# A change to a kernel

A Trainium2 kernel in raw Bass. Each change is traced through the code before it is run; then its result is given, and at the end why.

## The inputs

From the reference program:

~~~python
kernel_name = 'mk_adaln_d1_jaxref_r4_08cac4'
~~~

The reference program's inputs, by name, type and shape:

~~~text
L0_attn_X: float32 [2, 2048, 512]
L0_attn_S_n: float32 [2, 512]
L0_attn_W_Q: float32 [512, 512]
L0_attn_hh_b: float32 [512]
L0_attn_gn_weight: float32 [512]
L0_attn_gn_bias: float32 [512]
L0_ffn_lut: float32 [16]
L0_ffn_gate_idx: int32 [1376, 512]
L0_ffn_up_idx: int32 [1376, 512]
L0_ffn_down_idx: int32 [512, 1376]
L0_c: float32 [2, 512]
L0_wmod: float32 [512, 3072]
~~~

## The kernel

This version passes the check below. Parts that the changes do not touch are left out, as marked.

~~~python
from contextlib import ExitStack, contextmanager
import numpy as np
import concourse.bass as bass
from concourse import mybir
F32 = mybir.dt.float32
F16 = mybir.dt.float16
I32 = mybir.dt.int32
ALU = mybir.AluOpType
ACT = mybir.ActivationFunctionType
AX = mybir.AxisListType.X
RMAX = bass.bass_isa.ReduceOp.max
P = 128
BATCH, T, C = 2, 2048, 512
BLK = 512
A = BLK // P
K = C // P
NB = T // BLK
F = 1376
J = -(-F // P)
F_LAST = F - (J - 1) * P
GRP, GSZ = 32, 16
ROPE = 64
S = 2
G = BATCH * NB // S
LUT = 16
EPS = 1e-5
RSQRT_SEED = float(0x5F3759DF)
EXP1 = float(1 << 23)
SA, CA, GA, SB, CB, GB = range(6)
# ... lines 30 to 35 stand in the diff
        self.eng, self.sem, self.base, self.n = eng, sem, 0, 0
    def step(self, ins):
        ins.then_inc(self.sem, 1)
        self.n += 1
        self.eng.wait_ge(self.sem, self.base + self.n)
    @contextmanager
    def loop(self, first, end, per):
        start = self.base + self.n
        with self.eng.Fori(first, end) as i:
            self.base, self.n = start + (i - first) * per, 0
            yield i
            assert self.n == per, self.n
        self.base, self.n = start + (end - first) * per, 0
def reach(eng, sem, value):
    if not isinstance(value, int) or value > 0:
        eng.wait_ge(sem, value)
def build(nc, x, wq, hh_b, gn_w, gn_b, lut, idx, c_t, wmod, cos, sin, out):
    x2_dram = nc.dram_tensor("x2_dram", (BATCH, NB, P, A * C), F32, kind="Internal").ap()
# ... lines 54 to 57 left out
    with ExitStack() as ctx:
        def sb(name, shape, dt):
            return ctx.enter_context(nc.sbuf_tensor(name, shape, dt))
        def sem(name):
            return ctx.enter_context(nc.semaphore(name))
        w_all = sb("w_all", [P, 2 * 3 * J * BLK], F16)
        W = [w_all[:, h * 3 * J * BLK:(h + 1) * 3 * J * BLK] for h in range(2)]
        MOD_AT = (0, 8, NCH, 16, NCH + 16, NCH + 24)
        DIAG_AT = 24
        mod_w = [w_all[:, at * BLK:at * BLK + 2 * K * C].bitcast(F32).rearrange("p (k n) -> p k n", k=K)
                 for at in MOD_AT]
        diag = w_all[:, DIAG_AT * BLK:DIAG_AT * BLK + 2 * LUT * P].rearrange("p (h v n) -> p h v n", h=2, v=LUT)
        hid = [sb(f"hid{h}", [P, J * S * BLK], F16) for h in range(2)]
# ... lines 71 to 75 left out
        R = [sb(f"R{i}", [P, A * C], F32) for i in range(2)]
# ... lines 77 to 79 left out
        WQ = [sb(f"WQ{h}", [P, K, C], F16) for h in range(2)]
# ... lines 81 to 83 left out
        gaB = sb("gaB", [P, BATCH, C], F32)
# ... lines 85 to 87 left out
        vec = sb("vec", [P, 5, K, BATCH], F32)
# ... lines 89 to 91 left out
        lutS = sb("lutS", [P, LUT], F32)
        lutH = sb("lutH", [P, 2, LUT], F32)
        lut16 = sb("lut16", [P, LUT], F16)
        lutD = sb("lutD", [P, LUT // 2], F32)
# ... lines 96 to 98 left out
        gs = sb("gs", [P, 4, A * GRP], F32)
        col = sb("col", [P, 16], F32)
        hd = sb("hd", [P, S, BLK], F32)
        ps = ctx.enter_context(nc.psum_tensor("ps", [P, 8 * BLK], F32))
        def bank(i):
            return ps[:, i * BLK:(i + 1) * BLK]
        GU, TB, QY = (0, 1, 2, 3), (4, 5), (6, 7)
# ... lines 106 to 108 left out
        idx_sum = [part(hid[i][:, LUT * BLK:(LUT + 2) * BLK].bitcast(I32), 0) for i in range(2)]
        idx16 = [part(hid[i], LUT + 2) for i in range(2)]
        idx_sel = [h32[:, i].bitcast(I32) for i in range(2)]
        bit = [sq[:, i].bitcast(I32) for i in range(2)]
        mask = [xa[:, i].bitcast(I32) for i in range(3)]
        pairs = [[part(work, g) for g in range(8)], [part(R[g // 4], g % 4) for g in range(8)]]
        (c_wqmax, c_wqall, c_sq, c_isq, c_s, c_is, c_sh, c_kappa, c_kappa2, c_e, c_tmp) = \
            (col[:, i:i + 1] for i in range(11))
        x_in = sem("x_in"); x_in_h = sem("x_in_h"); rows_in = [sem("rows_in0"), sem("rows_in1")]
        wq_in = sem("wq_in"); const_in = sem("const_in"); rope_in = sem("rope_in")
        mod_in = [sem(f"mod_in{s}") for s in range(6)]
        idx_in = [sem("idx_in0"), sem("idx_in1")]
        x2_out = sem("x2_out"); y_out = [sem("y_out0"), sem("y_out1")]
        id_zero = sem("id_zero"); id_ready = sem("id_ready"); wq_all = sem("wq_all")
        dstep = sem("dstep")
        silu_c = sem("silu_c"); vec_mm = sem("vec_mm"); row_mm = sem("row_mm")
        vec_ready = sem("vec_ready"); row_ready = sem("row_ready")
        wq_max = sem("wq_max"); wq_ready = sem("wq_ready"); scales_ready = sem("scales_ready")
        ln_stats = sem("ln_stats"); xn_ready = sem("xn_ready"); xt_ready = sem("xt_ready")
        h32_ready = sem("h32_ready"); hi_ready = sem("hi_ready"); lo_ready = sem("lo_ready")
        q_ready = sem("q_ready"); q_taken = sem("q_taken"); pre_tanh = sem("pre_tanh"); tanh_ready = sem("tanh_ready")
# ... lines 130 to 142 stand in the diff
        R_D = [4, 5, 10, 11, 12, 13, 14, 15]
        @block.sync
        def _(sp):
            def load_x(src, m, tile=xa):
                reach(sp, xt_ready, K * m if tile is xa else 0)
                sp.dma_start(tile[:], src).then_inc(x_in if tile is xa else x_in_h, 16)
            def load_idx(w, par):
                if isinstance(w, int) and w < SUMMED:
                    reach(sp, idx16_ready, w - 1)
                    dest = idx_sum[par]
                else:
                    reach(sp, idx_used, w - 1 - SUMMED)
                    dest = idx_sel[par]
                sp.dma_start(dest, idx[w] if isinstance(w, int) else idx[bass.ds(w, 1)].squeeze(0)) \
                  .then_inc(idx_in[par], 16)
# ... lines 158 to 164 left out
            sp.dma_start(lutS[:], lut.partition_broadcast(P)).then_inc(const_in, 16)
# ... lines 166 to 172 left out
            for s in (SA, CA, GA):
                sp.dma_start(mod_w[s], mod_v[s]).then_inc(mod_in[s], 16)
# ... lines 175 to 177 left out
            for s in (SB, CB, GB):
                sp.dma_start(mod_w[s], mod_v[s]).then_inc(mod_in[s], 16)
# ... lines 180 to 223 left out
            for g in range(G):
                if g == 0:
                    sp.wait_ge(w_built, NCH)
                    load_ffn_block(S)
                if g == 1:
# ... lines 229 to 242 left out
                    sp.wait_ge(x2_out, 16 * BATCH * NB)
# ... lines 244 to 247 left out
            for r in range(2):
                sp.wait_ge(y_out[r], 16 * A * BATCH * NB // 2)
        @block.gpsimd
        def _(pool):
# ... lines 252 to 254 left out
                                    pattern=[[-1, P]], channel_multiplier=1).then_inc(id_ready, 1)
            pool.wait_ge(wq_max, 1)
            nc.gpsimd.partition_all_reduce(c_wqall, c_wqmax, P, RMAX).then_inc(wq_all, 1)
            def split_lo(m, hi, lo):
                for k in range(K):
                    pool.wait_ge(hi_ready, K * m + k + 1)
                    nc.gpsimd.tensor_tensor(lo[:, k], h32[:, k % 2], hi[:, k], ALU.subtract).then_inc(lo_ready, 1)
            def half_idx(w, par):
# ... lines 263 to 268 stand in the diff
                nc.gpsimd.tensor_tensor(lo, pairs[par][0], hi, ALU.subtract).then_inc(w_built, 1)
            pool.wait_ge(wq_ready, 1)
            half_idx(0, 0)
            half_idx(1, 1)
            split_lo(0, hq[0], hq[1])
            half_idx(2, 0)
            for q in range(NB - 1):
                w = AHEAD * q + AHEAD // 2
                half_idx(w + 1, 1)
                half_idx(w + 2, 0)
                split_lo(q + 1, hq[0], hq[1])
                half_idx(w + 3, 1)
                half_idx(w + 4, 0)
            for w in range(SUMMED - 5, SUMMED):
# ... lines 283 to 292 stand in the diff
                    with pool.Fori(LN_A[NB] + 1, LN_A[2 * NB - 1] + 1) as m:
                        split_lo(m, hq[0], hq[1])
                if g + 1 < G:
                    for s in range(S):
                        split_lo(LN_B[(g + 1) * S + s], h2[0][:, s], h2[1][:, s])
        @block.scalar
        def _(act):
            def norm(m, x_=xa):
                act.wait_ge(ln_stats, m + 1)
                for a in range(A):
                    ins = nc.scalar.activation(x_[:, a], x_[:, a], ACT.Identity,
                                               bias=ls[:, 3, a:a + 1], scale=ls[:, 2, a:a + 1])
                ins.then_inc(xn_ready, 1)
            def affine(m, scale, shift, b, dest, dest_free, banks=TB):
                for k2 in range(0, K, 2):
                    for k in (k2, k2 + 1):
                        act.wait_ge(xt_ready, K * m + k + 1)
                        reach(act, lo_ready, K * m + max(k - 1, 0))
                        nc.scalar.activation(h32[:, k % 2], bank(banks[k % len(banks)]), ACT.Identity,
                                             bias=vec[:, shift, k, b:b + 1], scale=vec[:, scale, k, b:b + 1]) \
# ... lines 313 to 318 left out
            def tanh(n, a):
                act.wait_ge(pre_tanh, A * n + a + 1)
                nc.scalar.activation(H[:, a], H[:, a], ACT.Tanh, scale=c_isq).then_inc(tanh_ready, 1)
            def square(n, a):
                act.wait_ge(centered, A * n + a + 1)
                reach(act, sq_summed, A * n + max(a - 1, 0))
                nc.scalar.activation(sq[:, a % 2], H[:, a], ACT.Square).then_inc(squared, 1)
            def silu(g, j, s):
                u = (g * J + j) * S + s
                act.wait_ge(gu_ready, u + 1)
                reach(act, hd_ready, u - 1)
                nc.scalar.activation(sg[:, s], bank(GU[2 * s]), ACT.Silu, scale=c_is).then_inc(silu_ready, 1)
            def hid_hi(g, j, s):
                u = (g * J + j) * S + s
                act.wait_ge(hd_ready, u + 1)
                nc.scalar.activation(hid[0][:, bass.ds((j * S + s) * BLK, BLK)], hd[:, s], ACT.Copy) \
                  .then_inc(hid_hi_ready, 1)
            def summed_out(w, par):
                act.wait_ge(w_sum, w + 1)
                nc.scalar.activation(w_all.rearrange("p (h n) -> p h n", h=2)[:, :, bass.ds(w * BLK, BLK)],
                                     ps[:, 2 * par * BLK:(2 * par + 2) * BLK].rearrange("p (h n) -> p h n", h=2),
                                     ACT.Copy).then_inc(w_built, 1)
# ... lines 341 to 347 stand in the diff
            act.wait_ge(const_in, 80)
            nc.scalar.activation(cT[:], cT[:], ACT.Silu).then_inc(silu_c, 1)
            act.wait_ge(vec_ready, 1)
            norm(0)
# ... lines 352 to 368 stand in the diff
                attn_block(q, False)
            attn_block(NB - 1, True)
            w = AHEAD * NB
            summed_out(w, 0)
            act.wait_ge(vec_ready, 2)
            norm(LN_B[0])
            affine(LN_B[0], CB, SB, 0, h2[0][:, 0], lambda: None)
            summed_out(w + 1, 1)
            norm(LN_B[1], H)
# ... lines 378 to 401 stand in the diff
                        silu(g, j, s)
                        hid_hi(g, j, s)
            for g in range(G):
                if g == 1:
                    norm(LN_A[NB])
                    gate_units(g, 0, 1)
                    affine(LN_A[NB], CA, SA, 1, hq[0], lambda: None)
                    gate_units(g, 1, 2)
                    def attn_unit_silu(q, i):
                        silu(g, 2 + 2 * q + i // S, i % S)
                    def attn_unit_hi(q, i):
# ... lines 413 to 422 stand in the diff
                        attn_unit_hi(q, 0); attn_unit_hi(q, 1)
                        for i in range(2, 2 * S):
                            attn_unit_silu(q, i); attn_unit_hi(q, i)
                    with act.Fori(0, NB - 1) as q:
                        attn_block(q, False)
                    attn_block(NB - 1, True)
                    gate_units(g, 2 + 2 * NB, J)
                if g > 1:
                    gate_units(g, 0, J)
                if g + 1 < G:
                    for s in range(S):
                        blk = (g + 1) * S + s
                        norm(LN_B[blk])
                        affine(LN_B[blk], CB, SB, blk // NB, h2[0][:, s], lambda: None, GU)
        @block.vector
        def _(dve):
            steps = Steps(dve, dstep)
            step = steps.step
            v = nc.vector
            def alone():
                v.memset(col[:, 15:16], 0.0)
# ... lines 444 to 450 left out
            def stats(m, x_=xa):
# ... lines 452 to 456 left out
                for a in range(A):
                    ins = v.bn_stats(st[:, a], x_[:, a])
                step(ins)
                alone()
                for a in range(A):
                    ins = v.bn_aggr(mv[:, a], st[:, a])
# ... lines 463 to 468 left out
            def rope_relu(n, q, a):
                reach(dve, pre_tanh, A * n + a)
                dve.wait_ge(q_ready, A * n + a + 1)
                Q = bank(QY[a % 2])
                half = ROPE // 2
                at = (q * A + a) * half
                cs, sn = cosT[:, bass.ds(at, half)], sinT[:, bass.ds(at, half)]
                Qr = Q[:, 0:ROPE].rearrange("p (i e) -> p e i", e=2)
                rot2 = gs2[:, 0:ROPE].rearrange("p (i e) -> p e i", e=2)
                tmp2 = gs2[:, ROPE:2 * ROPE].rearrange("p (i e) -> p e i", e=2)
                for e in range(2):
                    v.tensor_tensor(rot2[:, e], Qr[:, e], cs, ALU.mult)
                v.tensor_tensor(tmp2[:, 0], Qr[:, 1], sn, ALU.mult)
                step(v.tensor_tensor(tmp2[:, 1], Qr[:, 0], sn, ALU.mult))
                v.tensor_tensor(rot2[:, 0], rot2[:, 0], tmp2[:, 0], ALU.subtract)
                step(v.tensor_tensor(rot2[:, 1], rot2[:, 1], tmp2[:, 1], ALU.add))
                v.scalar_tensor_tensor(H[:, a, ROPE:], Q[:, ROPE:], 0.0, hhS[:, ROPE:], ALU.max, ALU.add) \
                 .then_inc(q_taken, 1)
                v.scalar_tensor_tensor(H[:, a, 0:ROPE], gs2[:, 0:ROPE], 0.0, hhS[:, 0:ROPE],
                                       ALU.max, ALU.add).then_inc(pre_tanh, 1)
            def center(n, a):
                dve.wait_ge(tanh_ready, A * n + a + 1)
                Hg = H[:, a].rearrange("p (g e) -> p g e", e=GSZ)
                sums = gs[:, 0, a * GRP:(a + 1) * GRP]
                step(v.tensor_reduce(sums, Hg, axis=AX, op=ALU.add))
                step(v.tensor_scalar(sums, sums, 1.0 / GSZ, None, ALU.mult))
                v.tensor_tensor(Hg, Hg, sums.unsqueeze(2).broadcast_to((P, GRP, GSZ)), ALU.subtract) \
                 .then_inc(centered, 1)
            def sum_squares(n, a):
                dve.wait_ge(squared, A * n + a + 1)
                v.tensor_reduce(gs[:, 1, a * GRP:(a + 1) * GRP], sq[:, a % 2].rearrange("p (g e) -> p g e", e=GSZ),
                                axis=AX, op=ALU.add).then_inc(sq_summed, 1)
# ... lines 501 to 510 left out
            def rows_ready(n, b, r, loads):
                dve.wait_ge(rows_in[r], 16 * loads)
                for k in range(K):
                    Rk = R[r][:, k * C:(k + 1) * C]
                    ins = v.scalar_tensor_tensor(Rk, gaB[:, b], gnb[:, k:k + 1], Rk, ALU.mult, ALU.add)
                step(ins)
            def residual(n, r):
                for k in range(K):
                    Rk = R[r][:, k * C:(k + 1) * C]
                    dve.wait_ge(gt_ready, K * n + k + 1)
                    v.scalar_tensor_tensor(Rk, bank(TB[k % 2]), gnw[:, k:k + 1], Rk, ALU.mult, ALU.add) \
                     .then_inc(x2_ready, 1)
            def masks(w, par):
                reach(dve, w_sum, w - 1)
                dve.wait_ge(idx16_ready, w + 1)
                for v_ in range(LUT):
                    ins = v.tensor_scalar(onehot[par][v_], idx16[par], float(v_), None, ALU.is_equal)
                ins.then_inc(onehot_ready, 1)
            def low_bit(w, par):
                dve.wait_ge(idx_in[par], 8 * (w - par) + 16)
                v.tensor_scalar(bit[par], idx_sel[par], 1, None, ALU.bitwise_and).then_inc(bit_ready, 1)
            def build_chunk(w, par, more=True):
                for i in range(3):
                    ins = v.tensor_scalar(mask[i], idx_sel[par], 2 << i, None, ALU.bitwise_and)
                ins.then_inc(idx_used, 1)
                if more:
# ... lines 537 to 542 stand in the diff
                    for at in range(0, 8, 2 * span):
                        ins = v.copy_predicated(g[at], mask[level], g[at + span])
                    step(ins)
                v.tensor_scalar(W[0][:, bass.ds(w * BLK, BLK)], g[0], 1.0, None, ALU.mult).then_inc(w_hi, 1)
            def hidden(g, j, s):
                u = (g * J + j) * S + s
                reach(dve, hid_ready, u - 1)
                dve.wait_ge(silu_ready, u + 1)
                v.scalar_tensor_tensor(hd[:, s], bank(GU[2 * s + 1]), c_kappa, sg[:, s], ALU.mult, ALU.mult) \
                 .then_inc(hd_ready, 1)
            def hid_lo(g, j, s):
                u = (g * J + j) * S + s
                dve.wait_ge(hid_hi_ready, u + 1)
                at = bass.ds((j * S + s) * BLK, BLK)
                v.tensor_tensor(hid[1][:, at], hd[:, s], hid[0][:, at], ALU.subtract).then_inc(hid_ready, 1)
            def down_out(g, s, q, b, par):
# ... lines 559 to 561 left out
                step(v.scalar_tensor_tensor(hd[:, par], bank(QY[par]), c_kappa2, gbB[:, b], ALU.mult, ALU.mult))
                Rq = R[r][:, bass.ds(q * C, C)]
                v.tensor_tensor(Rq, hd[:, par], Rq, ALU.add).then_inc(o_ready, 1)
# ... lines 565 to 588 left out
            step(v.tensor_scalar(lut16[:], lutS[:], 1.0, None, ALU.mult))
            step(v.tensor_scalar(lutH[:, 0], lut16[:], 1.0, None, ALU.mult))
            step(v.tensor_tensor(lutH[:, 1], lutS[:], lutH[:, 0], ALU.subtract))
            dve.wait_ge(id_ready, 1)
            for h in range(2):
                for v_ in range(LUT):
                    ins = v.tensor_scalar(diag[:, h, v_], ident[:], lutH[:, h, v_:v_ + 1], None, ALU.mult)
            ins.then_inc(diag_ready, 1)
            wq_f32 = hid[0][:, 0:2 * K * C].bitcast(F32)
            wq_s = hid[1][:, 0:2 * K * C].bitcast(F32)
# ... lines 599 to 601 left out
            stats(0)
            dve.wait_ge(wq_all, 1)
            exponent(c_e, c_wqall, 60, 186)
            field(c_sq, c_e, -1, 264)
            field(c_isq, c_sq, -1, 254)
            v.tensor_scalar(hhS[:], hhS[:], c_sq, None, ALU.mult)
            step(v.tensor_scalar(wq_s, wq_f32, c_sq, None, ALU.mult))
            step(v.tensor_scalar(WQ[0].rearrange("p k n -> p (k n)"), wq_s, 1.0, None, ALU.mult))
# ... lines 610 to 615 stand in the diff
                step(v.tensor_scalar(tmp2, tmp2, 0.25, None, ALU.max))
# ... lines 617 to 656 stand in the diff
                dve.wait_ge(row_mm, BATCH + b + 1)
                step(gate_of(gbB[:, b], bank(GU[2 + b]), hd[:, 0], hd[:, 1]))
            masks(AHEAD * NB + 1, 1)
            stats(LN_B[0])
# ... lines 661 to 687 stand in the diff
            ins.then_inc(w_built, 1)
            def gate_units(g, first, end):
                with steps.loop(first, end, 0) as j:
                    for s in range(S):
                        hidden(g, j, s)
                        hid_lo(g, j, s)
            for g in range(G):
                b = g * S // NB
# ... lines 696 to 719 stand in the diff
                if g > 1:
                    gate_units(g, 0, J)
                for s in range(S):
                    blk, nxt = g * S + s, (g + 1) * S + s
                    if g + 1 < G:
                        stats(LN_B[nxt])
                    dve.wait_ge(rows_in[R_D[blk] % 2], 16 * (R_D[blk] // 2 + 1))
                    with steps.loop(0, A // 2, 2) as i:
                        for par in range(2):
                            down_out(g, s, 2 * i + par, b, par)
        @block.tensor
        def _(pe):
            def transpose_x(m, a_blocks, x_=xa, banks=TB):
                pe.wait_ge(xn_ready, m + 1)
                for k in range(K):
                    if k == 0:
                        reach(pe, h32_ready, K * m)
                        reach(pe, x2_ready, K * a_blocks)
                    if k >= len(banks):
                        pe.wait_ge(h32_ready, K * m + k - 1)
                    for a in range(A):
                        ins = nc.tensor.transpose(bank(banks[k % len(banks)])[:, a * P:(a + 1) * P],
                                                  x_[:, a, k * P:(k + 1) * P], ident[:])
                    ins.then_inc(xt_ready, 1)
            def project(n, m, y_before):
                pe.wait_ge(lo_ready, K * (m + 1))
                reach(pe, o_ready, y_before)
                for a in range(A):
                    reach(pe, q_taken, A * n + max(a - 1, 0))
                    for k in range(K):
                        for i, (wp, hp) in enumerate(SPLIT):
                            ins = nc.tensor.matmul(bank(QY[a % 2]), hq[hp][:, k, a * P:(a + 1) * P], WQ[wp][:, k],
                                                   start=(k == 0 and i == 0), stop=(k == K - 1 and i == 2))
                    ins.then_inc(q_ready, 1)
            def transpose_g(n, m):
                pe.wait_ge(g_ready, n + 1)
                pe.wait_ge(h32_ready, K * (m + 1))
                for k in range(K):
                    if k >= 2:
                        pe.wait_ge(x2_ready, K * n + k - 1)
                    for a in range(A):
                        ins = nc.tensor.transpose(bank(TB[k % 2])[:, a * P:(a + 1) * P],
                                                  H[:, a, k * P:(k + 1) * P], ident[:])
                    ins.then_inc(gt_ready, 1)
            def sum_chunk(w, par, first=False):
                pe.wait_ge(onehot_ready, w + 1)
                reach(pe, w_built, w if first else w - 1)
                for h in range(2):
                    for v_ in range(LUT):
                        ins = nc.tensor.matmul(bank(GU[2 * par + h]), diag[:, h, v_], onehot[par][v_],
                                               start=v_ == 0, stop=v_ == LUT - 1)
                ins.then_inc(w_sum, 1)
            def gate_up(g, j, s):
                u = (g * J + j) * S + s
                reach(pe, hd_ready, u - 1)
                for t in range(2):
                    for k in range(K):
                        for i, (wp, hp) in enumerate(SPLIT):
                            at = (2 * j + t) * BLK + k * P
                            ins = nc.tensor.matmul(bank(GU[2 * s + t]), W[wp][:, bass.ds(at, P)], h2[hp][:, s, k],
                                                   start=(k == 0 and i == 0), stop=(k == K - 1 and i == 2))
                ins.then_inc(gu_ready, 1)
            def down(g, s, q, par, first=False):
                d = (g * S + s) * A + q
                reach(pe, o_ready, d - 1 if g or s or par else d)
                for j in range(J):
                    if first and j == J - 1:
                        pe.wait_ge(hid_ready, (g + 1) * J * S - S + s + 1)
                    for i, (wp, hp) in enumerate(SPLIT):
                        at = (j * S + s) * BLK + q * P
                        w_at = (2 * J + j) * BLK
# ... lines 791 to 803 stand in the diff
                pe.wait_ge(mod_in[s], 16)
                for b in range(BATCH):
                    for k in range(K):
                        ins = nc.tensor.matmul(bank(GU[first + b]), cT[:, k, b:b + 1].broadcast_to((P, P)),
                                               mod_w[s][:, k], start=k == 0, stop=k == K - 1)
# ... lines 809 to 839 stand in the diff
            transpose_x(LN_B[0], NB)
            sum_chunk(w + 1, 1)
            sum_chunk(w + 2, 0)
            transpose_x(LN_B[1], NB, H)
            sum_chunk(w + 3, 1)
            pe.wait_ge(w_built, SUMMED)
            for g in range(G):
                if g == 0:
                    for s in range(S):
                        pe.wait_ge(lo_ready, K * (LN_B[s] + 1))
                        gate_up(g, 0, s)
                    with pe.Fori(1, J) as j:
                        pe.wait_ge(w_built, 2 * j + 2)
                        for s in range(S):
                            gate_up(g, j, s)
                    pe.wait_ge(w_built, NCH + 1)
                else:
                    pe.wait_ge(lo_ready, K * (LN_B[S * g + 1] + 1))
                if g == 1:
                    for s in range(S):
                        gate_up(g, 0, s)
                    transpose_x(LN_A[NB], NB)
                    for s in range(S):
                        gate_up(g, 1, s)
                    def attn_block(q, last):
                        n, m = NB + q, LN_A[NB] + q
                        project(n, m, A * S * g)
                        gate_up(g, 2 + 2 * q, 0)
                        gate_up(g, 2 + 2 * q, 1)
# ... lines 869 to 876 stand in the diff
                    for s in range(S):
                        gate_up(g, J - 1, s)
                if g > 1:
                    with pe.Fori(0, J) as j:
                        for s in range(S):
                            gate_up(g, j, s)
                pe.wait_ge(hid_ready, (g + 1) * J * S - S)
                for s in range(S):
                    down(g, s, 0, 0, True)
                    down(g, s, 1, 1)
                    if g + 1 < G:
                        pe.wait_ge(hd_ready, (g + 1) * J * S)
                        transpose_x(LN_B[(g + 1) * S + s], NB if g < 1 else 2 * NB, banks=GU)
# ... lines 890 to 892 left out
def chunks(gate_idx, up_idx, down_idx):
    def padded(a):
        return np.concatenate([a, np.zeros((J * P - F,) + a.shape[1:], a.dtype)])
# ... lines 896 to 898 left out
    gate_up = np.stack([by_channel(gate_idx), by_channel(up_idx)], axis=1).reshape(2 * J, P, BLK)
# ... lines 900 to 923 left out
~~~

## The check

Each version is built for the chip and then run in the instruction-level simulator with its race detector on. The run must end, and the outputs must be finite and agree with the reference within bounds. A version can fail by a data race, a semaphore race, a deadlock, NaN or inf, wrong values, a read of memory that it has not written, or a refusal by the build. The simulator fills memory that was never written with NaN and refuses most reads of bytes that still belong to an earlier tile. The race detector takes semaphore waits and drains, with what follows from them, as order. Queue order serves between TensorE's matmuls and transposes, except in the row-tile case below; on another engine it does not order a compute instruction's write after an earlier compute instruction's read, whatever the distance. It also counts as data races, when nothing orders them, two engines on one PSUM bank and 32-partition quadrant, reads included; two matmuls from different row tiles of one tiling mode into one bank and quadrant; and two Pool instructions in which different Q7 cores both read or both write the same 16 partitions, the cores being counted from each operand's start partition. A wait on an engine's compute instruction covers its earlier compute instructions. Most reads of SBUF or PSUM bytes last written under another tensor's name are refused, padding included.

## Change 1, to the kernel above

~~~diff
--- before.py
+++ after.py
@@ -30,6 +30,7 @@
 NCH = 3 * J
 AHEAD = 4
 SUMMED = AHEAD * NB + 4
+POOL_PAIRS = 2
 SPLIT = ((0, 0), (0, 1), (1, 0))
 class Steps:
     def __init__(self, eng, sem):
@@ -130,13 +131,12 @@
         centered = sem("centered"); squared = sem("squared"); sq_summed = sem("sq_summed")
         g_ready = sem("g_ready"); gt_ready = sem("gt_ready"); x2_ready = sem("x2_ready")
         idx_used = sem("idx_used"); diag_ready = sem("diag_ready"); idx16_ready = sem("idx16_ready")
-        onehot_ready = sem("onehot_ready"); w_sum = sem("w_sum"); bit_ready = sem("bit_ready"); w_hi = sem("w_hi"); pairs_ready = sem("pairs_ready"); w_built = sem("w_built")
+        onehot_ready = sem("onehot_ready"); w_sum = sem("w_sum"); bit_ready = sem("bit_ready"); w_hi = sem("w_hi"); pool_pairs = sem("pool_pairs"); pairs_ready = sem("pairs_ready"); w_built = sem("w_built")
         gu_ready = sem("gu_ready"); silu_ready = sem("silu_ready"); hd_ready = sem("hd_ready")
         hid_hi_ready = sem("hid_hi_ready"); hid_ready = sem("hid_ready")
         y_ready = sem("y_ready"); o_ready = sem("o_ready")
         block = ctx.enter_context(nc.Block())
-        PAIRS_OF_J = (2 * J - 1 - (NCH - SUMMED)) // 2
-        assert 1 + 2 * PAIRS_OF_J + 2 * (J - 1 - 2 * PAIRS_OF_J) == NCH - SUMMED
+        SELECT_AFTER = ([0] + [S + u for u in range(S * (J - 1)) if u % 4 != 3])[:NCH - SUMMED]
         LN_A = [0, 1, 2, 3, 8, 9, 10, 11]
         LN_B = [4, 5, 6, 7, 12, 13, 14, 15]
         R_A = [0, 1, 2, 3, 6, 7, 8, 9]
@@ -263,6 +263,13 @@
                 reach(pool, onehot_ready, w - 1)
                 pool.wait_ge(idx_in[par], 8 * (w - par) + 16)
                 nc.gpsimd.tensor_copy(idx16[par], idx_sum[par]).then_inc(idx16_ready, 1)
+            def some_pairs(w, par):
+                pool.wait_ge(bit_ready, w - SUMMED + 1)
+                pool.wait_ge(w_built, w - 1)
+                for g in range(POOL_PAIRS):
+                    ins = nc.gpsimd.tensor_scalar(pairs[par][g], bit[par], lutD[:, g:g + 1],
+                                                  lutS[:, 2 * g:2 * g + 1], ALU.mult, ALU.add)
+                ins.then_inc(pool_pairs, 1)
             def table_lo(w, par):
                 pool.wait_ge(w_hi, w - SUMMED + 1)
                 hi, lo = (W[h][:, bass.ds(w * BLK, BLK)] for h in range(2))
@@ -283,10 +290,18 @@
                 half_idx(w, w % 2)
             for s in range(S):
                 split_lo(LN_B[s], h2[0][:, s], h2[1][:, s])
-            with pool.Fori(SUMMED // 2, NCH // 2) as i:
-                for par in range(2):
-                    table_lo(2 * i + par, par)
-            table_lo(NCH - 1, 0)
+            some_pairs(SUMMED, SUMMED % 2)
+            w = SUMMED
+            for u in range(S * J):
+                if u in SELECT_AFTER and w + 1 < NCH:
+                    some_pairs(w + 1, (w + 1) % 2)
+                at = ((u // S) * S + u % S) * BLK
+                pool.wait_ge(hid_hi_ready, u + 1)
+                nc.gpsimd.tensor_tensor(hid[1][:, at:at + BLK], hd[:, u % S], hid[0][:, at:at + BLK],
+                                        ALU.subtract).then_inc(hid_ready, 1)
+                if u in SELECT_AFTER:
+                    table_lo(w, w % 2)
+                    w += 1
             for g in range(G):
                 if g == 1:
                     split_lo(LN_A[NB], hq[0], hq[1])
@@ -341,7 +356,7 @@
             def pair_tables(w, par):
                 act.wait_ge(bit_ready, w - SUMMED + 1)
                 act.wait_ge(w_built, w - 1)
-                for g in range(8):
+                for g in range(POOL_PAIRS, 8):
                     ins = nc.scalar.activation(pairs[par][g], bit[par], ACT.Identity,
                                                bias=lutS[:, 2 * g:2 * g + 1], scale=lutD[:, g:g + 1])
                 ins.then_inc(pairs_ready, 1)
@@ -352,17 +367,15 @@
             affine(0, CA, SA, 0, hq[0], lambda: None)
             def attn_block(q, last):
                 w = AHEAD * q
-                tanh(q, 0); tanh(q, 1); square(q, 0); tanh(q, 2); square(q, 1); tanh(q, 3)
-                summed_out(w, 0)
+                tanh(q, 0); tanh(q, 1); square(q, 0); tanh(q, 2); square(q, 1)
                 if not last:
                     norm(q + 1)
-                square(q, 2)
-                if last:
-                    square(q, 3)
+                tanh(q, 3)
+                summed_out(w, 0)
+                square(q, 2); square(q, 3)
                 summed_out(w + 1, 1)
                 if not last:
                     affine(q + 1, CA, SA, 0, hq[0], lambda: act.wait_ge(q_ready, A * q + A))
-                    square(q, 3)
                 summed_out(w + 2, 0)
                 summed_out(w + 3, 1)
             with act.Fori(0, NB - 1) as q:
@@ -378,24 +391,14 @@
             summed_out(w + 2, 0)
             affine(LN_B[1], CB, SB, 0, h2[0][:, 1], lambda: None)
             summed_out(w + 3, 1)
-            def tables_unit(j, s, w=None, par=None):
-                silu(0, j, s)
-                if w is not None:
-                    pair_tables(w, par)
-                hid_hi(0, j, s)
-            pair_tables(SUMMED, 0)
-            tables_unit(0, 0)
-            tables_unit(0, 1, SUMMED + 1, 1)
-            with act.Fori(0, PAIRS_OF_J) as i:
-                for jj in range(2):
-                    j = 2 * i + 1 + jj
-                    tables_unit(j, 0)
-                    tables_unit(j, 1, SUMMED + 2 * i + 2 + jj, jj)
-            w = SUMMED + 2 * PAIRS_OF_J + 2
-            for j in range(1 + 2 * PAIRS_OF_J, J):
-                for s in range(S):
-                    tables_unit(j, s, w if w < NCH else None, w % 2)
+            pair_tables(SUMMED, SUMMED % 2)
+            w = SUMMED + 1
+            for u in range(S * J):
+                silu(0, u // S, u % S)
+                if u in SELECT_AFTER and w < NCH:
+                    pair_tables(w, w % 2)
                     w += 1
+                hid_hi(0, u // S, u % S)
             def gate_units(g, first, end):
                 with act.Fori(first, end) as j:
                     for s in range(S):
@@ -413,10 +416,10 @@
                         hid_hi(g, 2 + 2 * q + i // S, i % S)
                     def attn_block(q, last):
                         n, m = NB + q, LN_A[NB] + q
-                        tanh(n, 0); tanh(n, 1); square(n, 0); tanh(n, 2); square(n, 1); tanh(n, 3)
+                        tanh(n, 0); tanh(n, 1); square(n, 0); tanh(n, 2); square(n, 1)
                         if not last:
                             norm(m + 1)
-                        square(n, 2); square(n, 3)
+                        tanh(n, 3); square(n, 2); square(n, 3)
                         attn_unit_silu(q, 0); attn_unit_silu(q, 1)
                         if not last:
                             affine(m + 1, CA, SA, 1, hq[0], lambda: act.wait_ge(q_ready, A * n + A))
@@ -537,6 +540,7 @@
                     low_bit(w + 1, 1 - par)
                 dve.wait_ge(idx_used, w - SUMMED + 1)
                 dve.wait_ge(pairs_ready, w - SUMMED + 1)
+                dve.wait_ge(pool_pairs, w - SUMMED + 1)
                 g = pairs[par]
                 for level, span in ((0, 1), (1, 2), (2, 4)):
                     alone()
@@ -610,6 +614,7 @@
             v.tensor_tensor(WQ[1].rearrange("p k n -> p (k n)"), wq_s, WQ[0].rearrange("p k n -> p (k n)"),
                             ALU.subtract).then_inc(wq_ready, 1)
             vps = bank(QY[1])[:, 0:5 * K * BATCH].rearrange("p (s k b) -> p s k b", s=5, k=K)
+            gate_ps = bank(GU[3])[:, 0:5 * K * BATCH].rearrange("p (s k b) -> p s k b", s=5, k=K)
             def gate_of(dst, src, tmp, tmp2):
                 v.tensor_scalar(tmp, src, 0.0, 2.0, ALU.is_ge, ALU.mult)
                 magnitude(tmp2, src)
@@ -617,40 +622,45 @@
                 return v.scalar_tensor_tensor(dst, tmp, 1.0, tmp2, ALU.subtract, ALU.mult)
             dve.wait_ge(vec_mm, 1)
             v.tensor_copy(vec[:, SA], vps[:, SA])
-            v.tensor_scalar(vec[:, CA], vps[:, CA], 1.0, None, ALU.add)
-            gv = vps[:, GA].rearrange("p k b -> p (k b)")
-            gate_of(vec[:, GA].rearrange("p k b -> p (k b)"), gv, gs[:, 0, 0:K * BATCH], gs[:, 1, 0:K * BATCH]) \
-                .then_inc(vec_ready, 1)
-            for b in range(BATCH):
-                dve.wait_ge(row_mm, b + 1)
-                reach(dve, row_ready, b)
-                gate_of(gaB[:, b], bank(GU[b]), hd[:, 0], hd[:, 1]).then_inc(row_ready, 1)
+            v.tensor_scalar(vec[:, CA], vps[:, CA], 1.0, None, ALU.add).then_inc(vec_ready, 1)
             dve.wait_ge(rope_in, 32)
+            def gates_of_attn():
+                dve.wait_ge(vec_mm, 2)
+                flat = lambda t: t.rearrange("p k b -> p (k b)")
+                step(gate_of(flat(vec[:, GA]), flat(gate_ps[:, GA]), gs[:, 3, 0:K * BATCH],
+                             gs[:, 3, K * BATCH:2 * K * BATCH]))
+                for b in range(BATCH):
+                    dve.wait_ge(row_mm, b + 1)
+                    step(gate_of(gaB[:, b], bank(GU[b]), hd[:, 0], hd[:, 1]))
+                    ins = v.memset(col[:, 14:15], 0.0)
+                ins.then_inc(row_ready, 1)
             masks(0, 0)
             def attn_block(q, half, last):
                 w = AHEAD * q
-                rows_ready(q, 0, half, (q - half) // 2 + 1)
-                rope_relu(q, q, 0); rope_relu(q, q, 1); center(q, 0); rope_relu(q, q, 2)
-                center(q, 1); rope_relu(q, q, 3)
-                masks(w + 1, 1)
+                if q:
+                    rows_ready(q, 0, half, (q - half) // 2 + 1)
+                rope_relu(q, q, 0); rope_relu(q, q, 1); center(q, 0); rope_relu(q, q, 2); center(q, 1)
                 if not last:
                     stats(q + 1)
-                sum_squares(q, 0); center(q, 2); sum_squares(q, 1)
+                rope_relu(q, q, 3)
+                if not q:
+                    gates_of_attn()
+                masks(w + 1, 1)
+                sum_squares(q, 0); center(q, 2); sum_squares(q, 1); center(q, 3)
                 if not last:
                     masks(w + 2, 0)
-                center(q, 3); sum_squares(q, 2); sum_squares(q, 3)
+                sum_squares(q, 2); sum_squares(q, 3)
                 group_scale(q, 0)
-                if not last:
-                    masks(w + 3, 1)
-                else:
-                    masks(w + 2, 0)
+                if not q:
+                    rows_ready(q, 0, half, 1)
+                masks(*((w + 2, 0) if last else (w + 3, 1)))
                 residual(q, half)
+                masks(*((w + 3, 1) if last else (w + 4, 0)))
                 if last:
-                    masks(w + 3, 1)
-                masks(w + 4, 0)
+                    masks(w + 4, 0)
             for q in range(NB):
                 attn_block(q, q % 2, q == NB - 1)
-            dve.wait_ge(vec_mm, 2)
+            dve.wait_ge(vec_mm, 3)
             v.tensor_copy(vec[:, SB], vps[:, SB])
             v.tensor_scalar(vec[:, CB], vps[:, CB], 1.0, None, ALU.add).then_inc(vec_ready, 1)
             for b in range(BATCH):
@@ -661,27 +671,13 @@
             masks(AHEAD * NB + 2, 0)
             stats(LN_B[1], H)
             masks(AHEAD * NB + 3, 1)
-            low_bit(SUMMED, 0)
-            def unit(j, s, lo=True):
-                hidden(0, j, s)
-                if lo:
-                    hid_lo(0, j - (1 - s), 1 - s)
-            unit(0, 0, False)
-            build_chunk(SUMMED, 0)
-            unit(0, 1)
-            with steps.loop(0, PAIRS_OF_J, 6) as i:
-                for jj in range(2):
-                    j = 2 * i + 1 + jj
-                    unit(j, 0)
-                    build_chunk(SUMMED + 2 * i + 1 + jj, 1 - jj)
-                    unit(j, 1)
-            w = SUMMED + 2 * PAIRS_OF_J + 1
-            for j in range(1 + 2 * PAIRS_OF_J, J):
-                for s in range(S):
-                    unit(j, s)
+            low_bit(SUMMED, SUMMED % 2)
+            w = SUMMED
+            for u in range(S * J):
+                hidden(0, u // S, u % S)
+                if u in SELECT_AFTER:
                     build_chunk(w, w % 2, w + 1 < NCH)
                     w += 1
-            hid_lo(0, J - 1, 1)
             dve.wait_ge(w_built, NCH)
             for h in range(2):
                 ins = v.memset(W[h][F_LAST:P, (NCH - 1) * BLK:], 0.0)
@@ -696,24 +692,25 @@
                 if g == 1:
                     stats(LN_A[NB])
                     gate_units(g, 0, 2)
-                    def attn_unit(q, i):
-                        j = 2 + 2 * q + i // S
-                        hidden(g, j, i % S)
-                        hid_lo(g, j, i % S)
+                    def attn_hidden(q, i):
+                        hidden(g, 2 + 2 * q + i // S, i % S)
+                    def attn_lo(q, i):
+                        hid_lo(g, 2 + 2 * q + i // S, i % S)
                     def attn_block(q, half, last):
                         n, m = NB + q, LN_A[NB] + q
-                        rope_relu(n, q, 0); rope_relu(n, q, 1); center(n, 0); rope_relu(n, q, 2)
-                        center(n, 1); sum_squares(n, 0); rope_relu(n, q, 3)
+                        rope_relu(n, q, 0); rope_relu(n, q, 1); center(n, 0); rope_relu(n, q, 2); center(n, 1)
                         if not last:
                             stats(m + 1)
-                        center(n, 2); sum_squares(n, 1); center(n, 3); sum_squares(n, 2); sum_squares(n, 3)
-                        attn_unit(q, 0)
+                        rope_relu(n, q, 3)
+                        sum_squares(n, 0); center(n, 2); sum_squares(n, 1); center(n, 3)
+                        sum_squares(n, 2); sum_squares(n, 3)
+                        attn_hidden(q, 0)
                         group_scale(n, 1)
+                        attn_lo(q, 0); attn_hidden(q, 1); attn_lo(q, 1)
                         rows_ready(n, 1, half, (R_A[NB] + q - half) // 2 + 1)
-                        attn_unit(q, 1)
+                        attn_hidden(q, 2); attn_lo(q, 2)
                         residual(n, half)
-                        attn_unit(q, 2)
-                        attn_unit(q, 3)
+                        attn_hidden(q, 3); attn_lo(q, 3)
                     for q in range(NB):
                         attn_block(q, q % 2, q == NB - 1)
                     gate_units(g, 2 + 2 * NB, J)
@@ -791,13 +788,13 @@
                         ins = nc.tensor.matmul(bank(QY[par]), hid[hp][:, bass.ds(at, P)], W[wp][:, w_at:w_at + BLK],
                                                start=(j == 0 and i == 0), stop=(j == J - 1 and i == 2))
                 ins.then_inc(y_ready, 1)
-            def mod_vec(sections, slot):
+            def mod_vec(sections, to=QY[1]):
                 for s in sections:
                     pe.wait_ge(mod_in[s], 16)
                     for kb in range(K):
-                        at = (slot(s) * K + kb) * BATCH
+                        at = (s * K + kb) * BATCH
                         for k in range(K):
-                            ins = nc.tensor.matmul(bank(QY[1])[:, at:at + BATCH], mod_w[s][:, k, kb * P:(kb + 1) * P],
+                            ins = nc.tensor.matmul(bank(to)[:, at:at + BATCH], mod_w[s][:, k, kb * P:(kb + 1) * P],
                                                    cT[:, k], start=k == 0, stop=k == K - 1)
                 ins.then_inc(vec_mm, 1)
             def mod_row(s, first):
@@ -809,31 +806,34 @@
                     ins.then_inc(row_mm, 1)
             pe.wait_ge(silu_c, 1)
             pe.wait_ge(id_ready, 1)
-            mod_vec((SA, CA, GA), lambda s: s)
-            mod_row(GA, 0)
+            mod_vec((SA, CA))
             pe.wait_ge(wq_ready, 1)
             transpose_x(0, 0)
             pe.wait_ge(diag_ready, 1)
-            pe.wait_ge(row_ready, BATCH)
-            def attn_block(q, last):
+            def attn_block(q, first=False, last=False):
                 w = AHEAD * q
                 project(q, q, 0)
+                if first:
+                    mod_vec((GA,), GU[3])
+                    mod_row(GA, 0)
+                    pe.wait_ge(row_ready, 1)
                 sum_chunk(w, 0, True)
                 sum_chunk(w + 1, 1)
-                if not last:
-                    transpose_x(q + 1, q)
                 if last:
                     transpose_g(q, q)
+                else:
+                    transpose_x(q + 1, q)
                 sum_chunk(w + 2, 0)
+                sum_chunk(w + 3, 1)
                 if not last:
                     transpose_g(q, q + 1)
-                sum_chunk(w + 3, 1)
-            with pe.Fori(0, NB - 1) as q:
-                attn_block(q, False)
-            attn_block(NB - 1, True)
+            attn_block(0, first=True)
+            with pe.Fori(1, NB - 1) as q:
+                attn_block(q)
+            attn_block(NB - 1, last=True)
             w = AHEAD * NB
             pe.wait_ge(w_built, w)
-            mod_vec((SB, CB), lambda s: s)
+            mod_vec((SB, CB))
             mod_row(GB, 2)
             sum_chunk(w, 0)
             pe.wait_ge(vec_ready, 2)
@@ -869,8 +869,8 @@
                         if not last:
                             transpose_x(m + 1, n)
                         gate_up(g, 3 + 2 * q, 0)
+                        gate_up(g, 3 + 2 * q, 1)
                         transpose_g(n, m if last else m + 1)
-                        gate_up(g, 3 + 2 * q, 1)
                     with pe.Fori(0, NB - 1) as q:
                         attn_block(q, False)
                     attn_block(NB - 1, True)
~~~

### Trace

1. Hunks in order.
 - Constants: `POOL_PAIRS = 2`, semaphore `pool_pairs`, and `SELECT_AFTER` in place of `PAIRS_OF_J`.
 - Pool: `some_pairs` writes `pairs[par][0..1]`. An unrolled loop makes `hid[1]` and calls `table_lo`.
 - ACT: `pair_tables` covers g 2..7, `norm(q + 1)` precedes `tanh(q, 3)`, and the table loop is unrolled.
 - DVE: waits `pool_pairs`. The GA gates move into `gates_of_attn` (bank 3, banks 0 and 1, `gs[:, 3]`, `hd`, `col[:, 14]`), masks, stats and `rows_ready` are reordered, and `hid_lo` leaves g = 0.
 - DVE, g = 1: units are reordered.
 - PE: `mod_vec` takes a bank, the GA work follows `project(0)`, `transpose_g` follows `sum_chunk(w + 3)`, and in g = 1 `transpose_g` comes last.

2. Constants. J = 11, NCH = 33, SUMMED = 20, so 13 selected chunks remain. The comprehension gives 0, then 2,3,4, 6,7,8, 10,11,12, 14,15,16: exactly 13 entries. DVE builds 20..32. ACT makes tables 20, then 21..32 at the first 12 entries, and `w < NCH` stops the 13th. Pool does the same with `w + 1 < NCH`. The counts agree on three engines.

3. Is bank 7 still being read when `project(0)` writes it? At a = 1, `reach(pe, q_taken, 0)` waits for nothing, and the old `row_ready` wait has moved. `project` waits `lo_ready` 4, which comes from `split_lo(0)`, from ACT's `affine(0)`, after `act.wait_ge(vec_ready, 1)`. DVE's CA instruction gives that increment, and it covers the SA copy before it. The reads of bank 7 are ordered.

4. `mod_vec((GA,), GU[3])` writes bank 3 at columns from (2*4+kb)*2, which is `gate_ps[:, GA]`. `mod_row` writes banks 0 and 1. DVE waits `vec_mm` 2, then `row_mm` b+1, so while PE fills bank 1 DVE is in bank 3 or 0. `sum_chunk(0)` (banks 0, 1) and `sum_chunk(1)` (banks 2, 3) follow `pe.wait_ge(row_ready, 1)`. The single increment sits on the last `col` memset, after `step(gate_of(...))`. The two memsets of column 14 have a `step` wait between them. `vec_mm` reaches 3 for SB/CB and DVE waits 3.

5. Does a chunk overwrite GA's weights early? GA lies at block 33 of `w_all`, which is `W[1]` chunks 0..7. `summed_out(0)` waits `w_sum` 1, from a matmul later on PE than the GA ones. TensorE matmuls complete in program order, by the Trainium skill's TensorE page. Closed.

6. Scratch. `gs[:, 3]` replaces sections 0 and 1, and `center(0, 0)` now uses section 0 earlier. `gs2` and `group_scale` are defined in lines left out. `gs2` as an alias of `gs[:, 3]` would matter, because `rope_relu(3)` ends with an unwaited read, but nothing printed makes it one. `hd` is otherwise untouched until the FFN. `group_scale(0, 0)` and `rows_ready(0)` both come after the gates.

7. First attention trip, q = 0.
 - DVE runs rope 0, 1, center 0, rope 2, center 1, `stats(1)`, rope 3. `stats(1)` needs x block 1, whose load waits `xt_ready` 4, given before `project(0)`.
 - ACT's norm(1) needs only that, and tanh 3 follows.
 - PE waits `row_ready`, given after rope 3. `sum_chunk(0)` uses `masks(0)`.
 - ACT's square 2 and square 3, behind `summed_out(0)`, need `sq_summed` 1 and 2. DVE gives those before `masks(2)`.
 - Pool's `half_idx(4)` needs `onehot_ready` 3, from `masks(2)`, which waits `w_sum` 1. `split_lo(1)` then runs, interleaved with ACT's affine(1), whose `hi_ready` it waits for.
 - `sum_chunk(3)` needs `onehot_ready` 4 and `w_built` 2. `masks(3)` precedes `residual`, and `summed_out(1)` precedes affine. `transpose_g(0)` follows and `residual` ends. No cycle.

8. Middle and last, q = 2 and 3. With w = 8, `half_idx(12)` needs `masks(10)`, which is before `residual`. At q = 3 PE does `transpose_g` after `sum_chunk(13)`. DVE does `masks(14)`, needing `w_sum` 13, before `residual`, then 15 and 16. The order closes. SP's issue order for x and index loads is in lines 180 to 223, left out. `stats(q + 1)` now precedes `masks(w + 1)`, so an index load queued far ahead of `load_x` could matter. The printed lines do not show one.

9. `some_pairs(20)` on Pool: who last used `pairs[0]` in `work`? Pool first runs `split_lo(LN_B[1])`, which waits for every `hi_ready` of that block, hence for the transposes of `H`. For `pairs[1]` in `R`, Pool waits `bit_ready` 2 and `w_built` 20, the same waits as ACT. Reuse: `some_pairs(22)` waits `w_built` 21, its own `table_lo(20)`, which waited `w_hi` 1. DVE's reads precede `w_hi`.

10. `bit[par]` now has a Pool reader. `low_bit(22)` runs in `build_chunk(21)`, after `build_chunk(20)` waited `pairs_ready` 1 and `pool_pairs` 1. Closed. Operands: int32 in, two fp32 `[P, 1]` scalars, fp32 out, all SBUF, no PSUM. All 128 partitions from 0, so each Q7 core stays in its own 16. `lutS` and `lutD` writes are behind DVE's `bit_ready`.

11. Does the table phase cycle? At u = 0 Pool and ACT wait `bit_ready` 2, raised by `low_bit(21)` inside `build_chunk(20)` before that waits for pairs of 20, already issued. ACT then does hid_hi(0), Pool hid lo(0) and `table_lo(20)`. At u = 2, tables 22 need `w_built` 21 (given) and `bit_ready` 3 (from `build_chunk(21)`). At u = 3, tables 23 need 22, given by Pool at u = 2. At u = 16 chunk 32 is built, and units 17..21 carry none. PE's j = 10 needs `w_built` 22, given after u = 2. No cycle.

12. `hid_ready` has Pool increments 1..22, then DVE's. Can they mix? DVE's first comes in g = 1, after `down_out(0, 1, ...)`, behind PE's `down` wait for 22. `hidden(u)` waits `hid_ready` u-1, so `hd[:, u % 2]` is rewritten only after Pool read it. `w_built`: ACT's 20 precede `pairs_ready`, which precedes `w_hi` and Pool's 21st. No semaphore race.

13. The g = 1 order, u0 the first unit. PE's gate_up of u0+3 needs `hd_ready` u0+2, from `attn_hidden(q, 1)`, now before `residual`. That is preceded by `attn_lo(q, 0)`, needing ACT's hi after affine. Affine needs `transpose_x`, issued before that gate_up, and `x2_ready` of the earlier block. `residual` then gets `transpose_g`, and nothing in it needs unit 3. Squares 2 and 3 get their `sq_summed` from `sum_squares` 0 and 1. Runs through.

14. Weighing. No fault found. The riskiest new access is PE's write of bank 7 in `project(0)` without the old `row_ready` wait, closed by `act.wait_ge(vec_ready, 1)` through `lo_ready`. What remains is the unseen SP order and the unseen `gs2`. The forecast is a pass.

Verdict before the run: it passes the check (chance of passing: 80 in 100).

### Result

The version failed with a data race.

~~~text
RaceCondition: Single-core race (core 0)
WRITE(hd) without proper synchronization with prior op READ(hd) which is Pool instruction #115, but this WRITE is only synchronized with Pool instructions through #114.
Prior Instruction I-779 :  PL TensorTensor wait:S[hid_hi_ready]>=22 out=[dt.float16@hid1_set+10752:[[11264, 128], [1, 512]]] in=[dt.float32@hd_set+512:[[1024, 128], [1, 512]], dt.float16@hid0_set+10752:[[11264, 128], [1, 512]]] op=AluOpType.subtract  update:S[hid_ready]++1
Current Instruction I-3427 : DVE TensorScalarPtr wait:S[y_ready]>=R[DVE_tmp_3424] out=[dt.float32@hd_set+512:[[1024, 128], [1, 512]]] in=[dt.float32@ps_set+3584:[[4096, 128], [1, 512]], dt.float32@col_set+8:[[16, 128], [1, 1]], dt.float32@gbB_set:[[1024, 128], [1, 512]]] op0=AluOpType.mult reverse0=False op1=AluOpType.mult reverse1=False apply_transpose=False is_tensor_scalar_addr=False is_scalar_tensor_tensor=True is_tensor_tensor_scan=False negate_second_output=False  update:S[dstep]++1
~~~

## Trying a fix

The message: the DVE write of `hd` columns 512 on, in block 0's `down_out` with `par` = 1, is ordered only behind Pool #114, while Pool #115 still may read `hd[:, 1]`. Pool #115 waits `hid_hi_ready` 22, so it is unit 21. The write waits `y_ready`, whose `down(0, 0, 1, 1)` follows `down(0, 0, 0, 0, True)`; that waits `hid_ready` 22 - 2 + 0 + 1 = 21, covering units 0 to 20. Only s = 1 waits 22. Moving the last subtraction from DVE's `hid_lo(0, J - 1, 1)` to Pool removed DVE's own order; step 12 checked only `hidden` as rewriter. DVE must see `hid_ready` 22 before the first `down_out`. A wait after the `w_built` memsets supplies it without delaying PE's first `down`. Later groups keep `hid_lo` on DVE, so no other printed place needs it.

~~~diff
--- before.py
+++ after.py
@@ -683,4 +683,5 @@
                 ins = v.memset(W[h][F_LAST:P, (NCH - 1) * BLK:], 0.0)
             ins.then_inc(w_built, 1)
+            dve.wait_ge(hid_ready, S * J)
             def gate_units(g, first, end):
                 with steps.loop(first, end, 0) as j:
~~~

The wait for 22 covers all of Pool's subtractions, so both halves of `hd` are free before `down_out`. It cannot close a cycle: unit 21 needs only ACT's `hid_hi` and DVE's `hidden(0, 10, 1)`, already issued, and the `w_built` increment PE needs comes first. DVE's own `hid_ready` increments come later, so the count is exact. The remaining risk is a second fault in the reordered g = 1 attention, which the stopped run had not reached. Chance of passing: 85 in 100.

The patched version passed the check.

The pass confirms that the added order removes the reported race and that no second fault shows in g = 1; the patched version was not run on a chip. It cures the fault. "DVE must see `hid_ready` 22 before the first `down_out`" is too strict: with `par` = 0 the write needs only 21. The wait also holds back `stats` of the next block. Raising PE's wait in the s = 0 `down` could mend it too.

## Why change 1 failed

The rule is the check's: a write needs a wait that covers another engine's earlier read. Before the change that read was DVE's own, and later waits on DVE's steps, such as `step(ins)` in `stats`, covered it. The Trainium skill's architecture page calls unsynchronised concurrent access to one memory a real hazard. On a chip, a late Pool read would put a wrong low half in `hid[1]`; the matmuls in between probably leave Pool time (not run).

The trace in hindsight. Step 12 went wrong: "`hidden(u)` waits `hid_ready` u-1, so `hd[:, u % 2]` is rewritten only after Pool read it." It assumed that `hidden` is the only writer of `hd`. The printed `down_out` writes `hd[:, par]` too, and no `hidden` of g = 0 follows the last unit to wait for its read.

The same step's "PE's `down` wait for 22" is right where it was used, for the s = 1 downs, but the step did not look at s = 0. The printed `(g + 1) * J * S - S + s + 1`, set against Pool's 22 increments, gives the fault before any run.

Step 6's "`hd` is otherwise untouched until the FFN" is false too: the printed gates of `gbB` use `hd[:, 0]` and `hd[:, 1]` as scratch after the attention blocks. Both their writes and their reads are DVE's, with `step` waits, so this caused no failure, but it is another writer that a list would have shown.

Step 14 therefore ranked the wrong access as riskiest. The chunk counts of steps 2 and 11 hold on recount, as does the conclusion that increments of `hid_ready` do not mix. The patched version needed no further change, so the g = 1 order of step 13 and the two left-out places that step 14 named brought no failure in the check.

To carry over. When a read moves to another engine, list every later writer of that buffer, scratch reuse in the next phase included, and compute which increment of the new reader each writer's wait chain proves, for the last unit especially.
